# A change to a kernel

A Trainium2 kernel in raw Bass. Each change is traced through the code before it is run; then its result is given, and at the end why.

## The inputs

From the reference program:

~~~python
kernel_name = 'mk_sandwich_d2_jaxref_r8_7b5e5b'
~~~

The reference program's inputs, by name, type and shape:

~~~text
L0_attn_x: float32 [8, 256, 128]
L0_attn_w_qkv: float32 [384, 128]
L0_attn_w_out: float32 [128, 128]
L0_attn_b_out: float32 [128]
L0_attn_norm_g: float32 [1, 16, 1, 1]
L0_attn_norm_b: float32 [1, 16, 1, 1]
L0_ffn_Wqkv: float32 [6, 128, 3072]
L0_ffn_q_scale: float32 [6, 64]
L0_ffn_k_scale: float32 [6, 64]
L0_ffn_Wo: float32 [6, 1024, 128]
L0_ffn_ln_g: float32 [6, 128]
L0_ffn_ln_b: float32 [6, 128]
L0_ffn_W1: float32 [6, 128, 682]
L0_ffn_b1: float32 [6, 682]
L0_ffn_W2: float32 [6, 341, 128]
L0_ffn_b2: float32 [6, 128]
L1_attn_Wq: float32 [128, 128]
L1_attn_Wk: float32 [128, 128]
L1_attn_Wv: float32 [128, 128]
L1_attn_Wo: float32 [128, 128]
L1_attn_rel_emb: float32 [32, 16]
L1_ffn_gate_w: float32 [128, 8]
L1_ffn_gate_b: float32 [8]
L1_ffn_w1: float32 [8, 128, 512]
L1_ffn_b1: float32 [8, 512]
L1_ffn_w2: float32 [8, 512, 128]
L1_ffn_b2: float32 [8, 128]
~~~

## The kernel

This version passes the check below. Parts that the changes do not touch are left out, as marked.

~~~python
from contextlib import ExitStack
import concourse.bass as bass
from concourse import mybir
from concourse.alu_op_type import AluOpType as ALU
ACT = mybir.ActivationFunctionType
F32 = mybir.dt.float32
BF16 = mybir.dt.bfloat16
AX = mybir.AxisListType.X
P = 128
B, S, DIM, H = 8, 256, 128, 16
TOK = B * S
DEPTH = 6
ITEMS = DEPTH * B
DH = 64
PAIRS = H // 2
WIN = 32
NW = S // WIN
FF = int(DIM * 4 * 2 / 3)
FFR = FF - 2 * P
HD = DIM // H
NE, EF = 8, 512
# ... lines 22 to 28 stand in the diff
    COL[_name] = (NCONST, NCONST + _width)
    NCONST += _width
EARLY = COL["rot"][0]
LN_S1 = 0
LN_S2 = LN_S1 + 3 * (B // 2)
# ... lines 34 to 37 left out
def unit_b(j):
    return LN_S1 + (3 * j + 2 if j < B // 2 - 1 else 3 * j + 1)
# ... lines 40 to 48 stand in the diff
        eng.wait_ge(s, value)
def build(nc, a, out):
    ctx = ExitStack()
    with ctx:
        def sb(name, shape, dt=F32):
            return ctx.enter_context(nc.sbuf_tensor(name, shape, dt))
        def sem(name):
            return ctx.enter_context(nc.semaphore(name))
        bank = [ctx.enter_context(nc.psum_tensor(f"bank{i}", [P, 512], F32)) for i in range(5)]
        obank = ctx.enter_context(nc.psum_tensor("obank", [P, 2, 512], F32))
        lnbank = ctx.enter_context(nc.psum_tensor("lnbank", [P, 512], F32))
        vbank = lnbank
        cst = sb("cst", [P, NCONST])
        cbf = sb("cbf", [P, P + 2 * 512], BF16)
        def const(name):
            return cst[:, COL[name][0]:COL[name][1]]
        ident, onesm, blk = const("ident"), const("onesm"), const("blk")
        ident_bf = cbf[:, 0:P]
# ... lines 67 to 73 stand in the diff
        lnt = sb("lnt", [P, 512])
        lnv = sb("lnv", [P, 4])
        lnr = sb("lnr", [P, 4])
        wqk = sb("wqk", [P, 2 * H * DH])
        wv = sb("wv", [P, H * DH])
        wo = sb("wo", [P, PAIRS, DIM])
        w1 = sb("w1", [P, 2 * FF])
        w2 = sb("w2", [P, 3, DIM])
        lng = sb("lng", [P, DEPTH])
        lnb = sb("lnb", [P, DEPTH])
        b2c = sb("b2c", [P, DEPTH])
        b1a = sb("b1a", [P, 3, DEPTH])
# ... lines 86 to 102 stand in the diff
        mx = sb("mx", [P, 2, PAIRS])
        sh = sb("sh", [P, 2, 512])
        px = sb("px", [P, 2, 512])
        pT = sb("pT", [P, 2, 512])
        rd = sb("rd", [P, 2, PAIRS])
        ao = sb("ao", [P, 2, 512])
        aoT = sb("aoT", [P, PAIRS, S])
        ge = sb("ge", [P, 3, S])
        hT = sb("hT", [P, 3, S])
        vflat = vp[:, :, :, :].rearrange("p w q n -> p (w q n)")
# ... lines 113 to 119 stand in the diff
        s1nr, s1qg, s1o, s1y = (aoTf[:, 512 * i:512 * i + 512] for i in range(4))
        s1kv = rotf[:, 1024:2048].rearrange("p (i n) -> p i n", i=4)
        s1bd = rotf[:, 2048:2560].rearrange("p (c n) -> p c n", c=4)
        s1bv = rotf[:, 2560:2562]
# ... lines 124 to 162 left out
        ysq = sh[:, 1, :]
        yn = px[:, 0, :]
# ... lines 165 to 171 stand in the diff
        stored = sem("stored")
        vp_cleared = sem("vp_cleared")
        cleared, tab_done, masks_cast = sem("cleared"), sem("tab_done"), sem("masks_cast")
        ln_mean, ln_d, ln_sq, ln_var, ln_eps, ln_rstd, ln_wide, ln_done = (
            sem("ln_" + n) for n in ("mean", "d", "sq", "var", "eps", "rstd", "wide", "done"))
        s1 = {n: sem("s1_" + n) for n in ("wt", "wts", "xt", "x", "qkv", "sb", "g", "bd", "u", "pr", "n2",
                                          "n2m", "nr", "rn", "qg", "o", "os", "y", "ys", "x1")}
        z_ready = sem("z_ready")
# ... lines 180 to 188 stand in the diff
        o_full, rd_done, ao_done = sem("o_full"), sem("rd_done"), sem("ao_done")
        z1_done, xf_ready, ffn_in = sem("z1_done"), sem("xf_ready"), sem("ffn_in")
        ge_done, h_done = sem("ge_done"), sem("h_done")
        s3 = {n: sem("s3_" + n) for n in ("w", "proj", "part", "qk", "qm", "v", "full", "add", "mx", "px", "pn", "rdn",
                                          "ptf", "pts", "pv", "ot", "y", "ys", "u", "ub")}
        x2_ready, x3_ready = sem("x2_ready"), sem("x3_ready")
        s4 = {n: sem("s4_" + n) for n in ("gate", "xc", "xt", "xts", "d", "ex", "hf", "relu", "of", "ofr", "om", "acc",
# ... lines 196 to 202 left out
        def _(sp):
# ... lines 204 to 208 left out
            for col, name in enumerate(("L0_attn_norm_g", "L0_attn_norm_b")):
                per_head = a[name].rearrange("o h c d -> h (o c d)")
                sp.dma_start(nrm[:, col:col + 1], bass.AP(per_head.tensor, 0, [[1, H], [0, HD], [1, 1]])).then_inc(ld_s1, 16)
            sp.dma_start(relv[:, :], a["L1_attn_rel_emb"]).then_inc(ld_const, 16)
            sp.dma_start(work[:, 2], a["window_masks"].rearrange("p (r n) -> p r n", r=2)).then_inc(ld_tables, 16)
            sp.dma_start(cst[:, EARLY:], a["consts"][:, EARLY:]).then_inc(ld_tables, 16)
# ... lines 215 to 224 stand in the diff
                sp.dma_start(wo[:, :, :], a["L0_ffn_Wo"][l].rearrange("(c p) n -> p c n", p=P)).then_inc(ld_o, 16)
            def load_w1(l):
                sp.dma_start(w1[:, :], a["L0_ffn_W1"][l]).then_inc(ld_w1, 16)
# ... lines 228 to 235 stand in the diff
            load_w1(0)
            load_w2(0)
            for t, name in ((lng, "L0_ffn_ln_g"), (lnb, "L0_ffn_ln_b"), (b2c, "L0_ffn_b2")):
                sp.dma_start(t[:, :], a[name].rearrange("l p -> p l"), allow_slow_non_contiguous=True).then_inc(ld_vec, 16)
            for half, t in ((0, b1a), (1, b1g)):
                for c in range(3):
                    n = P if c < 2 else FFR
                    lo = half * FF + c * P
                    sp.dma_start(t[0:n, c, :], a["L0_ffn_b1"][:, lo:lo + n].rearrange("l p -> p l"), allow_slow_non_contiguous=True).then_inc(ld_vec, 16)
# ... lines 245 to 252 left out
            def load_xs(t, b, odd):
                wait(sp, z_ready, t + 1)
# ... lines 255 to 294 stand in the diff
                layer(l, False, False)
            layer(DEPTH - 1, False, True)
            sp.wait_ge(p_full, 8 * ITEMS)
# ... lines 298 to 300 left out
            src = a["L1_attn_Wo"].rearrange("(g j d) n -> j d g n", g=4, j=4)
# ... lines 302 to 314 left out
        def _(pe):
            def ln_mean_pe(src, w, u, b=lnbank):
                wait(pe, ln_done, u)
                nc.tensor.matmul(b[:, 0:w], onesm, src, start=True, stop=True).then_inc(ln_mean, 1)
            def ln_var_pe(w, u, b=lnbank):
                pe.wait_ge(ln_sq, u + 1)
                for i in range(w // P):
                    mm = nc.tensor.matmul(b[:, 2 * i:2 * i + 2], lnsq[:, i * P:i * P + P], onesm[:, 0:2], start=True, stop=True)
                mm.then_inc(ln_var, 1)
            def ln_wide_pe(w, u, b=lnbank):
                pe.wait_ge(ln_rstd, u + 1)
                for i in range(w // P):
                    mm = nc.tensor.matmul(b[:, i * P:i * P + P], lnr[:, i:i + 1].broadcast_to([P, P]), ident,
                                          start=True, stop=True)
                mm.then_inc(ln_wide, 1)
# ... lines 330 to 388 left out
                    nc.tensor.matmul(obank[:, 1, :], blk, s1pr, start=True, stop=True).then_inc(s1["n2"], 1)
# ... lines 390 to 400 left out
            for j in range(B // 2 + 1):
                for slot in range(9):
                    if j < B // 2:
# ... lines 404 to 427 stand in the diff
            def values(i, w, odd):
                if w == 0:
                    pe.wait_ge(ld_v, (i // B) * 16 + 16)
                wait(pe, v_done, 8 * i + 2 * w)
                for o in range(2):
                    mm = nc.tensor.matmul(vbank[64 * o:64 * o + 64, :], xs[:, odd, (2 * w + 1) * WIN:(2 * w + 3) * WIN],
# ... lines 434 to 446 stand in the diff
                        lo = r * P + w * WIN
                        keys = kT[:, 4 * g + q, :, lo:lo + 2 * WIN].rearrange("p o (s j) -> p o s j", s=2)
                        mm = nc.tensor.matmul(s[WIN * w:WIN * w + WIN, q * P:q * P + P], qT[:, 4 * g + q, lo:lo + WIN],
                                              keys if w % 2 else keys[:, :, ::-1, :], start=False, stop=True,
                                              skip_group_check=True)
                mm.then_inc(sc_full, 1)
            def turn_probs(i, k):
                pe.wait_ge(px_done, 4 * i + k + 1)
                wait(pe, pt_done, 8 * i + PT_PROBS[k])
                for q in range(4):
                    mm = nc.tensor.transpose(bank[4][:, q * P:q * P + P], px[:, k % 2, q * P:q * P + P], ident)
                mm.then_inc(pt_full, 1)
            def weigh(i, k):
# ... lines 460 to 464 left out
                for q in range(4):
                    for w in range(4):
                        mm = nc.tensor.matmul(obank[WIN * w:WIN * w + WIN, q // 2, (q % 2) * VB:(q % 2) * VB + VB],
                                              pT[:, k % 2, q * P + w * WIN:q * P + w * WIN + WIN],
                                              vp[:, 4 * r + w, 4 * g + q, :], start=True, stop=True)
                mm.then_inc(o_full, 1)
            def turn_out(i, k):
                pe.wait_ge(ao_done, 4 * i + k + 1)
                pe.wait_ge(pt_done, 8 * i + PT_OUT[k])
# ... lines 474 to 559 stand in the diff
            step(2, 0, True, True, True, False)
# ... lines 561 to 709 left out
        def _(act):
            def ln_sq_act(w, u):
                act.wait_ge(ln_d, u + 1)
                nc.scalar.activation(lnsq[:, 0:w], lnd[:, 0:w], ACT.Square).then_inc(ln_sq, 1)
# ... lines 714 to 724 left out
            def attend1(j, slot):
# ... lines 726 to 734 left out
                if slot == 5:
                    act.wait_ge(s1["o"], j + 1)
                    for bb in range(2):
                        last = nc.scalar.activation(s1o[:, bb * 256:bb * 256 + 256], obank[:, 0, bb * 256:bb * 256 + 256],
                                                    ACT.Identity, bias=s1bv[:, bb:bb + 1], scale=nrm[:, 0:1])
                    last.then_inc(s1["os"], 1)
# ... lines 741 to 745 left out
            for j in range(B // 2 + 1):
                for slot in range(9):
# ... lines 748 to 772 stand in the diff
                    last = nc.scalar.copy(qT[:, pairs, r * P:r * P + P], src)
                else:
                    lo = WIN + r * P
                    nc.scalar.copy(kT[0:64, pairs, 0, lo:lo + P], src[0:64])
                    last = nc.scalar.copy(kT[64:P, pairs, 1, lo:lo + P], src[64:P])
                last.then_inc(t_done, 1)
            def exps(i, k):
                act.wait_ge(sh_done, 4 * i + k + 1)
                wait(act, pt_full, 8 * i + (PT_PROBS[k - 2] + 1 if k >= 2 else PT_PROBS[k + 2] - 7))
                nc.scalar.activation(px[:, k % 2, :], sh[:, k % 2, :], ACT.Exp).then_inc(px_done, 1)
            def take_probs(i, k):
                act.wait_ge(pt_full, 8 * i + PT_PROBS[k] + 1)
                wait(act, o_full, 4 * i + k - 1)
                nc.scalar.copy(pT[:, k % 2, :], bank[4][:, :]).then_inc(pt_done, 1)
            def take_out(i, k):
                r, g = k // 2, k % 2
                act.wait_ge(pt_full, 8 * i + PT_OUT[k] + 1)
                if k == 0:
                    wait(act, po_full, i)
                nc.scalar.copy(aoT[:, 4 * g:4 * g + 4, r * P:r * P + P],
                               bank[4][:, :].rearrange("p (a n) -> p a n", a=4)).then_inc(pt_done, 1)
# ... lines 794 to 840 stand in the diff
            step(1, 1, True, True, False, False)
# ... lines 842 to 929 left out
        def _(dve):
            tt, red = nc.vector.tensor_tensor, nc.vector.tensor_reduce
            def ln_d_dve(src, w, u, b=lnbank):
                dve.wait_ge(ln_mean, u + 1)
                tt(lnd[:, 0:w], src, b[:, 0:w], ALU.subtract).then_inc(ln_d, 1)
            def ln_eps_dve(w, u, b=lnbank):
                dve.wait_ge(ln_var, u + 1)
                nc.vector.tensor_scalar(lnv[:, 0:w // P], b[:, 0:2 * (w // P)].rearrange("p (i o) -> p i o", o=2)[:, :, 0],
                                        1e-5, None, ALU.add).then_inc(ln_eps, 1)
            def ln_out_dve(dst, w, u, b=lnbank):
                dve.wait_ge(ln_wide, u + 1)
                tt(dst, lnd[:, 0:w], b[:, 0:w], ALU.mult).then_inc(ln_done, 1)
# ... lines 942 to 989 left out
                    nc.vector.tensor_scalar(s1n2, obank[:, 1, :], 1e-24, None, ALU.max).then_inc(s1["n2m"], 1)
# ... lines 991 to 1006 left out
            nc.vector.tensor_copy(maskv, work[:, 2]).then_inc(masks_cast, 1)
            dve.wait_ge(ld_vec, 16 * 11)
            rotc = const("rot").rearrange("p (k r d) -> p k r d", k=4, r=2)
            for k in range(2):
                scale = scales[:, k, :, :]
                tt(tab[:, :, 2 * k, :, :], rotc[:, 2 * k].unsqueeze(1).broadcast_to([P, DEPTH, 2, DH]),
# ... lines 1013 to 1044 stand in the diff
                wait(dve, px_done, 4 * i + k - 1)
                tt(heads(sh[:, k % 2, :]), heads(bank[b][:, :]), mx[:, k % 2, :].unsqueeze(2).broadcast_to([P, PAIRS, DH]),
                   ALU.subtract).then_inc(sh_done, 1)
            def divide_out(i, k):
                b = k % 2
                dve.wait_ge(o_full, 4 * i + k + 1)
                o = obank[:, :, 0:2 * VB].rearrange("p c (h n) -> p c h n", n=DH + 1)
                nc.vector.reciprocal(rd[:, b, :].rearrange("p (c h) -> p c h", c=2), o[:, :, :, DH]).then_inc(rd_done, 1)
                dve.wait_ge(rd_done, 4 * i + k + 1)
                wait(dve, pt_full, 8 * i + (PT_OUT[k - 2] + 1 if k >= 2 else PT_OUT[k + 2] - 7))
                tt(ao[:, b, :].rearrange("p (c h n) -> p c h n", c=2, h=4), o[:, :, :, 0:DH],
                   rd[:, b, :].rearrange("p (c h) -> p c h", c=2).unsqueeze(3).broadcast_to([P, 2, 4, DH]),
                   ALU.mult).then_inc(ao_done, 1)
            def add_attention(i):
                dve.wait_ge(po_full, i + 1)
                z = Z[:, i % B, :]
# ... lines 1061 to 1111 stand in the diff
            step(3, 1, True, True, True)
            with dve.Fori(4, ITEMS - 1, 2) as t:
# ... lines 1114 to 1277 left out
        @block.gpsimd
        def _(pool):
# ... lines 1280 to 1312 stand in the diff
            step(3, 1, True, True, True)
            with pool.Fori(4, ITEMS - 1, 2) as t:
# ... lines 1315 to 1323 left out
            for k in (0, 2):
                src = s3w[:, k * P:k * P + P].rearrange("p (h o d) -> p h o d", o=2, d=HD // 2)
                dst = s3w[:, k * P + P:k * P + 2 * P].rearrange("p (h o d) -> p h o d", o=2, d=HD // 2)
                nc.gpsimd.tensor_scalar(dst[:, :, 0, :], src[:, :, 1, :], -1.0, None, ALU.mult)
                last = nc.gpsimd.tensor_copy(dst[:, :, 1, :], src[:, :, 0, :])
# ... lines 1329 to 1373 left out
def constants():
# ... lines 1375 to 1383 left out
    half = np.arange(0, DH, 2, dtype=f)
# ... lines 1385 to 1390 left out
    scale = base[None, :] ** power[:, None]
    scale = np.concatenate([scale, scale], -1).astype(f)
    sign = np.where(np.arange(DH) < DH // 2, -1.0, 1.0).astype(f)
    cos, sin = np.cos(freqs), np.sin(freqs)
    inv = f(1.0) / scale
    rot = np.stack([cos * scale * f(8), sin * scale * sign * f(8), cos * inv, sin * inv * sign])
# ... lines 1397 to 1400 left out
    cos, sin, down = np.cos(emb), np.sin(emb), f(1.0 / math.sqrt(HD))
# ... lines 1402 to 1407 left out
    c["onehot"][bucket, np.arange(384)] = 1.0
    c["onehot"][:, dist < 0] = 0.0
    c["neg"] = np.tile(np.where(dist < 0, -1e9, 0.0).astype(f), (P, 1))
    e = np.arange(NE)
# ... lines 1412 to 1418 stand in the diff
    def own_first(m):
        return np.concatenate([m[:, WIN:], m[:, :WIN]], 1)
    tile = np.tile(np.concatenate([own_first(hidden), hidden] * 2, 0), (1, PAIRS))
    first = tile.copy()
    first[0:WIN] = np.tile(own_first(np.where(key < 0, -1e30, hidden)), (1, PAIRS))
# ... lines 1424 to 1444 left out
~~~

## The check

Each version is built for the chip and then run in the instruction-level simulator with its race detector on. The run must end, and the outputs must be finite and agree with the reference within bounds. A version can fail by a data race, a semaphore race, a deadlock, NaN or inf, wrong values, a read of memory that it has not written, or a refusal by the build. The simulator fills memory that was never written with NaN and refuses most reads of bytes that still belong to an earlier tile.

## Change 1, to the kernel above

~~~diff
--- before.py
+++ after.py
@@ -22,7 +22,7 @@
 VB = 2 * (DH + 1)
 KW = WIN + S
 WIDTHS = [("ident", P), ("onesm", P), ("blk", P), ("headm", H), ("onehot", 384), ("neg", 384), ("ones", WIN),
-          ("mhalf", PAIRS), ("rot", 4 * 2 * DH), ("rope", 4 * S), ("lower", NE * NE), ("upper", NE * NE)]
+          ("mhalf", H), ("rot", 4 * 2 * DH), ("rope", 4 * S), ("lower", NE * NE), ("upper", NE * NE)]
 COL = {}
 NCONST = 0
 for _name, _width in WIDTHS:
@@ -40,9 +40,9 @@
 JOBS = [job for n in range(0, H, 4)
         for job in ((0, range(n, n + 4)), (1, range(n, n + 2)), (1, range(n + 2, n + 4)))]
 NJ = len(JOBS)
-SC_BANK = (3, 2, 2, 3)
-PT_PROBS = (0, 1, 4, 5)
-PT_OUT = (2, 3, 6, 7)
+LAG = 4
+PT_PROBS = (0, 2, 4, 6)
+PT_OUT = (1, 3, 5, 7)
 GATE_OPS, TAIL_OPS = 13, 6
 def wait(eng, s, value):
     if not isinstance(value, int) or value > 0:
@@ -67,7 +67,8 @@
         maskv = cbf[:, P:].rearrange("p (r n) -> p r n", r=2)
         X = sb("X", [P, B, S])
         Z = sb("Z", [P, B, S])
-        work = sb("work", [P, 4, 2, 512])
+        qk = sb("qk", [P, 16, 512])
+        work = qk[:, 8:16, :].rearrange("p (k a) n -> p k a n", k=4)
         xin = work[:, 0:2].rearrange("p k a (i m) -> p (k a i) m", m=DIM)
         lnd = sb("lnd", [P, 512])
         lnsq = sb("lnsq", [P, 512])
@@ -86,17 +87,15 @@
         b1g = sb("b1g", [P, 3, DEPTH])
         scales = sb("scales", [P, 2, DEPTH, DH])
         tab = sb("tab", [P, DEPTH, 4, 2, DH])
-        touch = sb("touch", [P, 8])
         xs = sb("xs", [P, 2, KW])
         xf = sb("xf", [P, S])
-        sq = work[:, 0]
-        n2 = sb("n2", [P, 2, PAIRS])
-        n2m = sb("n2m", [P, 2, PAIRS])
-        rn = sb("rn", [P, 2, PAIRS])
+        n2 = sb("n2", [P, 2, H])
+        n2m = sb("n2m", [P, 2, H])
+        rn = sb("rn", [P, 2, H])
         qn = work[:, 1]
         t1 = work[:, 2]
         t2 = work[:, 3]
-        rot = sb("rot", [P, 8, 512])
+        rot = qk[:, 0:8, :]
         qT = sb("qT", [P, PAIRS, S])
         kT = sb("kT", [P, PAIRS, 2, KW])
         vp = sb("vp", [P, NW, PAIRS, VB])
@@ -113,7 +112,11 @@
         qTf = qT[:, :, :].rearrange("p a t -> p (a t)")
         aoTf = aoT[:, :, :].rearrange("p a t -> p (a t)")
         kTf = kT[:, :, :, :].rearrange("p a b t -> p (a b t)")
-        rotf = rot[:, :, :].rearrange("p c n -> p (c n)")
+        rotf = rot.rearrange("p c n -> p (c n)")
+        def square_of(c):
+            return 8 + 2 * ((c // 2) % 2) + c % 2
+        def swapped_of(c):
+            return 12 + 2 * ((c // 2) % 2) + c % 2
         w1raw = rotf[:, 0:512].rearrange("p (c m) -> p c m", c=4)
         w1t = rotf[:, 512:1024]
         s1xn, s1q, s1pr, s1n2 = (qTf[:, 512 * i:512 * i + 512] for i in range(4))
@@ -165,7 +168,8 @@
         outs = px[:, 1, :]
         ld_tables = sem("ld_tables")
         ld_const, ld_x, ld_s1, ld_vec = sem("ld_const"), sem("ld_x"), sem("ld_s1"), sem("ld_vec")
-        ld_q, ld_k, ld_v = sem("ld_q"), sem("ld_k"), sem("ld_v")
+        ld_qk = [[sem(f"ld_{n}{half}") for half in range(2)] for n in "qk"]
+        ld_v = sem("ld_v")
         ld_o, ld_w1, ld_w2 = sem("ld_o"), sem("ld_w1"), sem("ld_w2")
         ld_s3, ld_s4, ld_gate = sem("ld_s3"), sem("ld_s4"), sem("ld_gate")
         rel_in = sem("rel_in")
@@ -180,9 +184,9 @@
         xs_ready = sem("xs_ready")
         p_full, v_full, t_full = sem("p_full"), sem("v_full"), sem("t_full")
         v_even = [sem("v_even0"), sem("v_even1")]
-        raw_done, v_done, t_done = sem("raw_done"), sem("v_done"), sem("t_done")
+        v_done, t_done = sem("v_done"), sem("t_done")
         sq_done, n2_done, n2_raw, rn_done = sem("sq_done"), sem("n2_done"), sem("n2_raw"), sem("rn_done")
-        qn_done, t1_done, t2_done, rot_done = sem("qn_done"), sem("t1_done"), sem("t2_done"), sem("rot_done")
+        parts_done, sum_done, rot_done = sem("parts_done"), sem("sum_done"), sem("rot_done")
         sc_full, po_full, hd_full, ct_full = sem("sc_full"), sem("po_full"), sem("hd_full"), sem("ct_full")
         mx_done, sh_done, px_done = sem("mx_done"), sem("sh_done"), sem("px_done")
         pt_full, pt_done = sem("pt_full"), sem("pt_done")
@@ -215,10 +219,9 @@
             for k, name in enumerate(("L0_ffn_q_scale", "L0_ffn_k_scale")):
                 sp.dma_start(scales[:, k, :, :].rearrange("p l d -> p (l d)"),
                              a[name].rearrange("l d -> (l d)").partition_broadcast(P)).then_inc(ld_vec, 16)
-            def load_q(l):
-                sp.dma_start(wqk[:, 0:H * DH], a["L0_ffn_Wqkv"][l, :, 0:H * DH]).then_inc(ld_q, 16)
-            def load_k(l):
-                sp.dma_start(wqk[:, H * DH:2 * H * DH], a["L0_ffn_Wqkv"][l, :, H * DH:2 * H * DH]).then_inc(ld_k, 16)
+            def load_qk(l, kind, half):
+                lo = kind * H * DH + half * 512
+                sp.dma_start(wqk[:, lo:lo + 512], a["L0_ffn_Wqkv"][l, :, lo:lo + 512]).then_inc(ld_qk[kind][half], 16)
             def load_v(l):
                 sp.dma_start(wv[:, :], a["L0_ffn_Wqkv"][l, :, 2 * H * DH:3 * H * DH]).then_inc(ld_v, 16)
             def load_o(l):
@@ -228,8 +231,9 @@
             def load_w2(l):
                 sp.dma_start(w2[:, 0:2, :], a["L0_ffn_W2"][l, 0:2 * P, :].rearrange("(c p) n -> p c n", p=P)).then_inc(ld_w2, 16)
                 sp.dma_start(w2[0:FFR, 2, :], a["L0_ffn_W2"][l, 2 * P:FF, :]).then_inc(ld_w2, 16)
-            load_q(0)
-            load_k(0)
+            for half in range(2):
+                for kind in range(2):
+                    load_qk(0, kind, half)
             load_v(0)
             sp.wait_ge(cleared, 1)
             load_o(0)
@@ -255,40 +259,48 @@
                 wait(sp, v_full, 4 * t - 4)
                 sp.dma_start(xs[0:64, odd, WIN:KW], Z[0:64, b, :]).then_inc(xs_ready, 16)
                 sp.dma_start(xs[64:P, odd, WIN + 1:KW], Z[64:P, b, 0:S - 1]).then_inc(xs_ready, 16)
-            def spread_values(t, j):
-                sp.wait_ge(v_done, 8 * t + 2 * j + 2)
-                for slot, w in ((0, 2 * j), (1, 2 * j + 2)):
-                    for o in range(2):
-                        if w < NW:
-                            rows = slice(64 * o + WIN * slot, 64 * o + WIN * slot + WIN)
-                            sp.dma_start(vp[rows, w].rearrange("p q n -> p (q n)"),
-                                         vp[rows, 2 * j + 1].rearrange("p q n -> p (q n)")).then_inc(v_even[w // 4], 16)
+            def spread_values(t, j, slot):
+                w = 2 * j + 2 * slot
+                for o in range(2):
+                    rows = slice(64 * o + WIN * slot, 64 * o + WIN * slot + WIN)
+                    sp.dma_start(vp[rows, w].rearrange("p q n -> p (q n)"),
+                                 vp[rows, 2 * j + 1].rearrange("p q n -> p (q n)")).then_inc(v_even[w // 4], 16)
             def layer(l, first, last):
                 for n in range(B):
                     t = l * B + n
-                    spread_values(t, 0)
+                    sp.wait_ge(v_done, 8 * t + 2)
+                    spread_values(t, 0, 0)
+                    spread_values(t, 0, 1)
                     if n == B - 1 and not last:
-                        sp.wait_ge(p_full, 8 * t + 6)
-                        load_q(l + 1)
+                        for kind in range(2):
+                            sp.wait_ge(p_full, 8 * t + 5 + kind)
+                            load_qk(l + 1, kind, 0)
                     if n < B - 1 or not last:
                         load_xs(t + 1, (n + 1) % B, (n + 1) % 2)
-                    spread_values(t, 1)
+                    sp.wait_ge(v_done, 8 * t + 4)
+                    spread_values(t, 1, 0)
+                    wait(sp, o_full, 4 * t)
+                    spread_values(t, 1, 1)
                     if n == B - 1 and not last:
-                        sp.wait_ge(p_full, 8 * t + 8)
-                        load_k(l + 1)
-                    if n == 0 and not first:
-                        sp.wait_ge(po_full, t)
-                        load_o(l)
+                        for kind in range(2):
+                            sp.wait_ge(p_full, 8 * t + 7 + kind)
+                            load_qk(l + 1, kind, 1)
                     if n == 1 and not first:
                         sp.wait_ge(hd_full, 3 * t - 3)
                         load_w1(l)
                         sp.wait_ge(ct_full, t - 1)
                         load_w2(l)
-                    spread_values(t, 2)
+                    sp.wait_ge(v_done, 8 * t + 6)
+                    spread_values(t, 2, 0)
+                    spread_values(t, 2, 1)
                     if n == B - 1 and not last:
                         sp.wait_ge(v_full, 4 * t + 4)
                         load_v(l + 1)
-                    spread_values(t, 3)
+                    if n == 0 and not first:
+                        sp.wait_ge(po_full, t)
+                        load_o(l)
+                    sp.wait_ge(v_done, 8 * t + 8)
+                    spread_values(t, 3, 0)
             load_xs(0, 0, 0)
             layer(0, True, False)
             with sp.Fori(1, DEPTH - 1) as l:
@@ -404,24 +416,23 @@
                         attend1(j, slot)
                     norm_units(j, slot)
             def projection(t, s, odd):
-                r, kind, half = s // 4, (s // 2) % 2, s % 2
+                r, half, kind = s // 4, (s // 2) % 2, s % 2
                 if s == 0:
                     pe.wait_ge(xs_ready, 32 * t + 32)
-                    pe.wait_ge(ld_q, (t // B) * 16 + 16)
-                if s == 2:
-                    pe.wait_ge(ld_k, (t // B) * 16 + 16)
-                wait(pe, t_done, 8 * t + s - 2)
-                if isinstance(t, int) and (t, s) == (0, 2):
-                    pe.wait_ge(raw_done, 1)
+                if s < 4:
+                    pe.wait_ge(ld_qk[kind][half], (t // B) * 16 + 16)
+                wait(pe, t_done, 8 * t + s - LAG)
+                if isinstance(t, int) and t == 0 and 2 <= s <= LAG:
+                    pe.wait_ge(parts_done, s - 1)
                 lo = kind * H * DH + half * 512
                 nc.tensor.matmul(bank[s % 2][:, :], xs[:, odd, WIN + r * P:WIN + r * P + P], wqk[:, lo:lo + 512],
                                  start=True, stop=True).then_inc(p_full, 1)
             def turn(i, c, s, last=False):
-                pe.wait_ge(rot_done, 8 * i + c + 1)
-                if last:
+                pe.wait_ge(rot_done, 4 * i + c // 2 + 1)
+                if last and s >= 1:
                     pe.wait_ge(t_done, 8 * i + c - 1)
                 else:
-                    pe.wait_ge(raw_done, 8 * i + c + 2)
+                    pe.wait_ge(parts_done, 8 * i + min(c + LAG, 8))
                 for q in range(4):
                     mm = nc.tensor.transpose(bank[(s + 1) % 2][:, q * P:q * P + P], rot[:, c, q * P:q * P + P], ident)
                 mm.then_inc(t_full, 1)
@@ -434,13 +445,11 @@
                                           wv[:, :].rearrange("p (a o d) -> p o a d", o=2, d=DH)[:, o],
                                           start=True, stop=True)
                 mm.then_inc(v_full, 1)
-            def scores(i, k, *free):
+            def scores(i, k):
                 r, g = k // 2, k % 2
-                if g == 0:
-                    pe.wait_ge(t_done, 8 * i + 4 * r + 4)
-                for bank_free, count in free:
-                    wait(pe, bank_free, count)
-                s = bank[SC_BANK[k]]
+                pe.wait_ge(t_done, 8 * i + 2 * k + 2)
+                wait(pe, sh_done, 4 * i + k)
+                s = bank[3]
                 nc.tensor.matmul(s[:, :], ident_bf, maskv[:, r, :], start=True, stop=False, skip_group_check=True)
                 for q in range(4):
                     for w in range(4):
@@ -474,86 +483,68 @@
                 for q in range(4):
                     mm = nc.tensor.transpose(bank[4][:, q * P:q * P + P], ao[:, k % 2, q * P:q * P + P], ident)
                 mm.then_inc(pt_full, 1)
-            def project_out(i, part, next_scores):
-                if part == 0:
-                    pe.wait_ge(pt_done, 8 * i + 8)
-                    pe.wait_ge(ld_o, (i // B) * 16 + 16)
-                    if next_scores:
-                        pe.wait_ge(sh_done, 4 * i + 6)
-                for c in range(4 * part, 4 * part + 4):
+            def project_out(i):
+                pe.wait_ge(pt_done, 8 * i + 8)
+                pe.wait_ge(ld_o, (i // B) * 16 + 16)
+                pe.wait_ge(z_ready, B + i)
+                for c in range(PAIRS):
                     mm = nc.tensor.matmul(bank[2][:, 0:S], wo[:, c, :], aoT[:, c, :], start=(c == 0), stop=(c == PAIRS - 1))
-                if part == 1:
-                    mm.then_inc(po_full, 1)
-            def hidden(i, c, next_scores):
+                mm.then_inc(po_full, 1)
+            def hidden(i, c):
                 if c == 0:
                     pe.wait_ge(ffn_in, i + 1)
                     pe.wait_ge(ld_w1, (i // B) * 16 + 16)
-                if c == 2:
-                    pe.wait_ge(h_done, 3 * i + 1)
-                elif next_scores:
-                    pe.wait_ge(sh_done, 4 * i + 7 + c)
-                elif c == 1:
-                    pe.wait_ge(z_ready, B + i)
+                else:
+                    pe.wait_ge(h_done, 3 * i + c)
                 n = P if c < 2 else FFR
                 for half in range(2):
-                    mm = nc.tensor.matmul(bank[2 + c % 2][0:n, half * S:half * S + S], w1[:, half * FF + c * P:half * FF + c * P + n],
+                    mm = nc.tensor.matmul(bank[2][0:n, half * S:half * S + S], w1[:, half * FF + c * P:half * FF + c * P + n],
                                           lnt[:, S:2 * S], start=True, stop=True)
                 mm.then_inc(hd_full, 1)
-            def contract(i, next_scores):
+            def contract(i):
                 pe.wait_ge(h_done, 3 * i + 3)
                 pe.wait_ge(ld_w2, (i // B) * 32 + 32)
-                if next_scores:
-                    pe.wait_ge(sh_done, 4 * i + 9)
                 for c in range(3):
-                    mm = nc.tensor.matmul(bank[3][:, 0:S], w2[:, c, :], hT[:, c, :], start=(c == 0), stop=(c == 2))
+                    mm = nc.tensor.matmul(bank[2][:, 0:S], w2[:, c, :], hT[:, c, :], start=(c == 0), stop=(c == 2))
                 mm.then_inc(ct_full, 1)
             def step(t, odd, p0, p1, p2, p3=True):
                 i, f = t - 1, t - 2
                 for s in range(8):
                     if p0:
                         projection(t, s, odd)
-                    if s in (4, 5, 6) and p2:
-                        hidden(f, s - 4, p1)
-                    if s == 1 and p2:
-                        pe.wait_ge(xf_ready, f + 1)
-                        pe.wait_ge(z_ready, B + f)
-                        ln_mean_pe(xf[:, :], S, LN_S2 + f, bank[3])
-                    if s == 0 and p2:
-                        project_out(f, 1, p1)
-                    if s == 2 and p1:
-                        scores(i, 2, (sh_done, 4 * i + 2), (z1_done, i))
+                    if s in (0, 2, 4) and p1:
+                        scores(i, s // 2 + 1)
                     if s == 6 and p0:
-                        scores(t, 0, (sh_done, 4 * t), *([(h_done, 3 * f + 2)] if p2 else []))
-                    if s == 7 and p0:
-                        scores(t, 1, (sh_done, 4 * t - 1), *([(h_done, 3 * f + 3)] if p2 else []))
-                    if s >= 2 and p0:
-                        turn(t, s - 2, s)
-                    if s < 2 and p1:
-                        turn(i, s + 6, s, s == 1 and not p0)
-                    if s == 3 and p1:
-                        scores(i, 3, (ln_done, LN_S2 + i) if p2 else (sh_done, 4 * i + 1))
-                    if s == 5 and p0:
-                        values(t, 1, odd)
-                    if s in (0, 1, 4, 5) and p1:
-                        weigh(i, (0, 1, 0, 0, 2, 3)[s])
-                    if s in (0, 3, 4) and p1:
-                        turn_probs(i, (1, 0, 0, 2, 3)[s])
-                    if s in (1, 2, 5, 6) and p1:
-                        turn_out(i, (0, 0, 1, 0, 0, 2, 3)[s])
-                    if s == 1 and p2:
-                        ln_var_pe(S, LN_S2 + f, bank[3])
-                    if s == 7 and p2:
-                        contract(f, p0)
-                    if s in (3, 7) and p0:
+                        scores(t, 0)
+                    if s in (3, 5, 7) and p0:
                         values(t, s // 2 - 1, odd)
                     if s == 1 and p1:
                         values(i, 3, 1 - odd)
-                    if s == 2 and p2:
-                        ln_wide_pe(S, LN_S2 + f, bank[3])
+                    if s in (4, 5, 6) and p2:
+                        hidden(f, s - 4)
+                    if s == 7 and p2:
+                        contract(f)
+                    if s % 2 == 1 and p1:
+                        turn_out(i, s // 2)
+                    if s in (1, 3, 5) and p1:
+                        turn_probs(i, s // 2 + 1)
                     if s == 7 and p0:
                         turn_probs(t, 0)
-                    if s == 7 and p1:
-                        project_out(i, 0, p0)
+                    if s >= LAG and p0:
+                        turn(t, s - LAG, s)
+                    if s < LAG and p1:
+                        turn(i, s + 8 - LAG, s, not p0)
+                    if s % 2 == 0 and p1:
+                        weigh(i, s // 2)
+                    if s == 0 and p2:
+                        project_out(f)
+                    if s == 1 and p2:
+                        pe.wait_ge(xf_ready, f + 1)
+                        ln_mean_pe(xf[:, :], S, LN_S2 + f, bank[2])
+                    if s == 2 and p2:
+                        ln_var_pe(S, LN_S2 + f, bank[2])
+                    if s == 3 and p2:
+                        ln_wide_pe(S, LN_S2 + f, bank[2])
             pe.wait_ge(masks_cast, 1)
             step(0, 0, True, False, False, False)
             step(1, 1, True, True, False, False)
@@ -748,25 +739,23 @@
                     if j < B // 2:
                         attend1(j, slot)
                     norm_units(j, slot)
-            def take_raw(t, s):
+            def squares(t, s):
                 act.wait_ge(p_full, 8 * t + s + 1)
-                wait(act, n2_raw, 8 * t + s - 1)
-                nc.scalar.activation(sq[:, s % 2, :], bank[s % 2][:, :], ACT.Square).then_inc(sq_done, 1)
-                wait(act, t_full, 8 * t + s - 7)
-                nc.scalar.copy(rot[:, s, :], bank[s % 2][:, :]).then_inc(raw_done, 1)
-            def take_values(i, j, odd):
+                wait(act, n2_raw, 4 * t + s // 2 - 1)
+                nc.scalar.activation(qk[:, square_of(s), :], bank[s % 2][:, :], ACT.Square).then_inc(sq_done, 1)
+            def take_values(i, j):
                 act.wait_ge(v_full, 4 * i + j + 1)
-                if j < 2:
-                    wait(act, o_full, 4 * i - 2 + 2 * j)
-                src = vbank[64 * odd:64 * odd + 64, :].rearrange("p (a d) -> p a d", d=DH)
-                cols = slice(odd * (DH + 1), odd * (DH + 1) + DH)
-                lo = 64 * odd
-                nc.scalar.copy(vp[lo:lo + 64, 2 * j + 1, :, cols], src).then_inc(v_done, 1)
+                if j < 3:
+                    wait(act, o_full, 4 * i - 2 + j)
+                for o in (1, 0):
+                    lo = 64 * o
+                    src = vbank[lo:lo + 64, :].rearrange("p (a d) -> p a d", d=DH)
+                    cols = slice(o * (DH + 1), o * (DH + 1) + DH)
+                    nc.scalar.copy(vp[lo:lo + 64, 2 * j + 1, :, cols], src).then_inc(v_done, 1)
             def take_turned(i, c, s):
-                r, kind, half = c // 4, (c // 2) % 2, c % 2
+                r, half, kind = c // 4, (c // 2) % 2, c % 2
                 act.wait_ge(t_full, 8 * i + c + 1)
-                if c in (0, 2):
-                    wait(act, sc_full, 4 * i - 2 + c)
+                wait(act, sc_full, 4 * i + half - (3 if c in (0, 2) else 1))
                 src = bank[(s + 1) % 2][:, :].rearrange("p (a n) -> p a n", a=4)
                 pairs = slice(4 * half, 4 * half + 4)
                 if kind == 0:
@@ -794,47 +783,41 @@
             def gelu(i, c):
                 n = P if c < 2 else FFR
                 act.wait_ge(hd_full, 3 * i + c + 1)
-                nc.scalar.activation(ge[0:n, c, :], bank[2 + c % 2][0:n, S:2 * S], ACT.Gelu,
+                nc.scalar.activation(ge[0:n, c, :], bank[2][0:n, S:2 * S], ACT.Gelu,
                                      bias=b1g[0:n, c, bass.ds(i // B, 1)]).then_inc(ge_done, 1)
             def step(t, odd, p0, p1, p2, p3=True):
                 i, f = t - 1, t - 2
                 for s in range(8):
                     if p0:
-                        take_raw(t, s)
-                    if s == 3 and p1:
-                        exps(i, 2)
+                        squares(t, s)
+                    if s in (3, 5, 7) and p0:
+                        take_values(t, s // 2 - 1)
+                    if s == 1 and p1:
+                        take_values(i, 3)
+                    if s == 2 and p2:
+                        ln_sq_act(S, LN_S2 + f)
+                    if s in (5, 6) and p2:
+                        gelu(f, s - 4)
+                    if s % 2 == 1 and p1:
+                        take_out(i, s // 2)
+                    if s in (1, 3, 5) and p1:
+                        take_probs(i, s // 2 + 1)
                     if s == 7 and p0:
+                        take_probs(t, 0)
+                    if s >= LAG and p0:
+                        take_turned(t, s - LAG, s)
+                    if s < LAG and p1:
+                        take_turned(i, s + 8 - LAG, s)
+                    if s in (0, 2, 4) and p1:
+                        exps(i, s // 2 + 1)
+                    if s == 6 and p0:
                         exps(t, 0)
-                    if s >= 2 and p0:
-                        take_turned(t, s - 2, s)
-                    if s < 2 and p1:
-                        take_turned(i, s + 6, s)
-                    if s in (4, 5, 6) and p2:
-                        gelu(f, s - 4)
-                    if s == 0 and p2:
+                    if s == 1 and p2:
                         act.wait_ge(z1_done, f + 1)
                         nc.scalar.copy(xf[0:64, :], Z[0:64, f % B, :])
                         nc.scalar.copy(xf[64:P, 1:S], Z[64:P, f % B, 0:S - 1]).then_inc(xf_ready, 1)
-                    if s == 1 and p2:
-                        ln_sq_act(S, LN_S2 + f)
-                    if s in (4, 6) and p0:
-                        take_values(t, s // 2 - 2, 1)
-                    if s in (0, 2) and p1:
-                        take_values(i, s // 2 + 2, 1)
-                    if s in (0, 3, 4) and p1:
-                        take_probs(i, (1, 0, 0, 2, 3)[s])
-                    if s == 7 and p0:
-                        take_probs(t, 0)
-                    if s in (1, 2, 5, 6) and p1:
-                        take_out(i, (0, 0, 1, 0, 0, 2, 3)[s])
-                    if s == 3 and p1:
-                        exps(i, 3)
-                    if s == 7 and p0:
-                        exps(t, 1)
-                    if s in (3, 5, 7) and p0:
-                        take_values(t, s // 2 - 1, 0)
-                    if s == 1 and p1:
-                        take_values(i, 3, 0)
+                    if s == 4 and p2:
+                        gelu(f, 0)
             act.wait_ge(cleared, 1)
             act.wait_ge(ld_vec, 16 * 11)
             step(0, 0, True, False, False, False)
@@ -1013,32 +996,30 @@
                    scale.unsqueeze(2).broadcast_to([P, DEPTH, 2, DH]), ALU.mult)
                 for lo, other in ((0, DH // 2), (DH // 2, 0)):
                     last = tt(tab[:, :, 2 * k + 1, :, lo:lo + DH // 2],
-                              rotc[:, 2 * k + 1, :, lo:lo + DH // 2].unsqueeze(1).broadcast_to([P, DEPTH, 2, DH // 2]),
-                              scale[:, :, other:other + DH // 2].unsqueeze(2).broadcast_to([P, DEPTH, 2, DH // 2]), ALU.mult)
+                              rotc[:, 2 * k + 1, :, other:other + DH // 2].unsqueeze(1).broadcast_to([P, DEPTH, 2, DH // 2]),
+                              scale[:, :, lo:lo + DH // 2].unsqueeze(2).broadcast_to([P, DEPTH, 2, DH // 2]), ALU.mult)
             last.then_inc(tab_done, 1)
             dve.wait_ge(tab_done, 1)
             def heads(ap):
                 return ap.rearrange("p (h d) -> p h d", d=DH)
-            def norms(t, c):
+            def parts(t, c):
+                r, kind = c // 4, c % 2
                 dve.wait_ge(sq_done, 8 * t + c + 1)
-                red(n2[:, c % 2, :], heads(sq[:, c % 2, :]), AX, ALU.add).then_inc(n2_raw, 1)
-                dve.wait_ge(n2_raw, 8 * t + c + 1)
-                nc.vector.tensor_scalar(n2m[:, c % 2, :], n2[:, c % 2, :], 1e-24, None, ALU.max).then_inc(n2_done, 1)
-            def normalise(t, c):
-                r, kind = c // 4, (c // 2) % 2
-                dve.wait_ge(raw_done, 8 * t + c + 1)
-                dve.wait_ge(rn_done, 8 * t + c + 1)
-                tt(heads(qn[:, c % 2, :]), heads(rot[:, c, :]), rn[:, c % 2, :].unsqueeze(2).broadcast_to([P, PAIRS, DH]),
-                   ALU.mult).then_inc(qn_done, 1)
-                dve.wait_ge(qn_done, 8 * t + c + 1)
-                cos = tab[:, bass.ds(t // B, 1), 2 * kind, r, :].broadcast_to([P, PAIRS, DH])
-                tt(heads(t1[:, c % 2, :]), heads(qn[:, c % 2, :]), cos, ALU.mult).then_inc(t1_done, 1)
-            def rotated(t, c):
-                dve.wait_ge(t1_done, 8 * t + c + 1)
-                dve.wait_ge(t2_done, 8 * t + c + 1)
-                tt(rot[:, c, :], t1[:, c % 2, :], t2[:, c % 2, :], ALU.add).then_inc(rot_done, 1)
+                wait(dve, t_full, 8 * t + c - 7)
+                wait(dve, sum_done, 4 * t + c // 2 - 1)
+                both = slice(c, swapped_of(c) + 1, swapped_of(c) - c)
+                table = tab[:, bass.ds(t // B, 1), 2 * kind:2 * kind + 2, r, :].rearrange("p l o d -> p o l d")
+                tt(qk[:, both, :].rearrange("p o (h d) -> p o h d", d=DH),
+                   heads(bank[c % 2][:, :]).unsqueeze(1).broadcast_to([P, 2, PAIRS, DH]),
+                   table.broadcast_to([P, 2, PAIRS, DH]), ALU.mult).then_inc(parts_done, 1)
+            def norms(t, m):
+                lo = square_of(2 * m)
+                red(n2[:, m % 2, :], qk[:, lo:lo + 2, :].rearrange("p a (h d) -> p (a h) d", d=DH), AX, ALU.add).then_inc(n2_raw, 1)
+                dve.wait_ge(n2_raw, 4 * t + m + 1)
+                wait(dve, rn_done, 4 * t + m - 1)
+                nc.vector.tensor_scalar(n2m[:, m % 2, :], n2[:, m % 2, :], 1e-24, None, ALU.max).then_inc(n2_done, 1)
             def shift_scores(i, k):
-                b = SC_BANK[k]
+                b = 3
                 dve.wait_ge(sc_full, 4 * i + k + 1)
                 red(mx[:, k % 2, :], heads(bank[b][:, :]), AX, ALU.max).then_inc(mx_done, 1)
                 dve.wait_ge(mx_done, 4 * i + k + 1)
@@ -1061,51 +1042,45 @@
                 tt(z, z, bank[2][:, 0:S], ALU.add).then_inc(z1_done, 1)
             def scale_norm(i):
                 l = bass.ds(i // B, 1)
-                ln_out_dve(lnt[:, 0:S], S, LN_S2 + i, bank[3])
+                ln_out_dve(lnt[:, 0:S], S, LN_S2 + i, bank[2])
                 dve.wait_ge(ln_done, i + (LN_S2 + 1))
                 nc.vector.tensor_scalar(lnt[:, S:2 * S], lnt[:, 0:S], lng[:, l], lnb[:, l], ALU.mult, ALU.add).then_inc(ffn_in, 1)
             def gate(i, c):
                 l = bass.ds(i // B, 1)
                 n = P if c < 2 else FFR
                 dve.wait_ge(ge_done, 3 * i + c + 1)
-                nc.vector.scalar_tensor_tensor(out=hT[0:n, c, :], in0=bank[2 + c % 2][0:n, 0:S], scalar=b1a[0:n, c, l],
+                nc.vector.scalar_tensor_tensor(out=hT[0:n, c, :], in0=bank[2][0:n, 0:S], scalar=b1a[0:n, c, l],
                                                in1=ge[0:n, c, :], op0=ALU.add, op1=ALU.mult).then_inc(h_done, 1)
             def add_feed_forward(i):
                 dve.wait_ge(ct_full, i + 1)
                 z = Z[:, i % B, :]
-                nc.vector.scalar_tensor_tensor(out=z, in0=bank[3][:, 0:S], scalar=b2c[:, bass.ds(i // B, 1)], in1=z, op0=ALU.add,
+                nc.vector.scalar_tensor_tensor(out=z, in0=bank[2][:, 0:S], scalar=b2c[:, bass.ds(i // B, 1)], in1=z, op0=ALU.add,
                                                op1=ALU.add).then_inc(z_ready, 1)
             def step(t, odd, p0, p1, p2, p3=True):
                 i, f = t - 1, t - 2
                 for s in range(8):
+                    if s == 0 and p3:
+                        add_feed_forward(t - 3)
+                    if s == 1 and p2:
+                        add_attention(f)
+                    if s == 3 and p2:
+                        ln_eps_dve(S, LN_S2 + f, bank[2])
+                    if s == 4 and p2:
+                        scale_norm(f)
                     if s in (5, 6, 7) and p2:
                         gate(f, s - 5)
-                    if s == 1 and p2:
-                        ln_d_dve(xf[:, :], S, LN_S2 + f, bank[3])
+                    if p0:
+                        parts(t, s)
                     if s == 2 and p2:
-                        ln_eps_dve(S, LN_S2 + f, bank[3])
-                    if s >= 1 and p0:
-                        normalise(t, s - 1)
-                    if s == 0 and p1:
-                        normalise(i, 7)
-                    if s == 0 and p2:
-                        add_attention(f)
-                    if p0:
-                        norms(t, s)
-                    if s in (0, 1, 4, 5) and p1:
-                        divide_out(i, (0, 1, 0, 0, 2, 3)[s])
-                    if s in (2, 3) and p1:
-                        shift_scores(i, s)
-                    if s in (6, 7) and p0:
-                        shift_scores(t, s - 6)
-                    if s == 0 and p3:
-                        add_feed_forward(t - 3)
-                    if s >= 1 and p0:
-                        rotated(t, s - 1)
-                    if s == 0 and p1:
-                        rotated(i, 7)
-                    if s == 2 and p2:
-                        scale_norm(f)
+                        ln_d_dve(xf[:, :], S, LN_S2 + f, bank[2])
+                    if s in (0, 2, 4) and p1:
+                        shift_scores(i, s // 2 + 1)
+                    if s == 6 and p0:
+                        shift_scores(t, 0)
+                    if s % 2 == 1 and p0:
+                        norms(t, s // 2)
+                    if s % 2 == 0 and p1:
+                        divide_out(i, s // 2)
             step(0, 0, True, False, False, False)
             step(1, 1, True, True, False, False)
             step(2, 0, True, True, True, False)
@@ -1280,33 +1255,31 @@
             tt = nc.gpsimd.tensor_tensor
             nc.gpsimd.memset(vp[:, :, :, :], 0.0).then_inc(vp_cleared, 1)
             pool.wait_ge(ld_const, 32)
-            def inverse_norms(t, c):
-                pool.wait_ge(n2_done, 8 * t + c + 1)
-                tt(rn[:, c % 2, :], n2m[:, c % 2, :], const("mhalf"), ALU.pow).then_inc(rn_done, 1)
-            def sines(t, c):
-                r, kind = c // 4, (c // 2) % 2
-                pool.wait_ge(qn_done, 8 * t + c + 1)
-                tt(touch[:, c:c + 1], const("mhalf")[:, 0:1], const("mhalf")[:, 0:1], ALU.mult)
-                swapped = qn[:, c % 2, :].rearrange("p (h o d) -> p h o d", o=2, d=DH // 2)[:, :, ::-1, :]
-                sin = tab[:, bass.ds(t // B, 1), 2 * kind + 1, r, :].rearrange("p l (o d) -> p l o d", o=2)\
-                    .broadcast_to([P, PAIRS, 2, DH // 2])
-                tt(t2[:, c % 2, :].rearrange("p (h o d) -> p h o d", o=2, d=DH // 2), swapped, sin, ALU.mult).then_inc(t2_done, 1)
+            def rotate(t, m):
+                pair = rot[:, 2 * m:2 * m + 2, :]
+                lo = swapped_of(2 * m)
+                pool.wait_ge(parts_done, 8 * t + 2 * m + 2)
+                halves = "p a (h o d) -> p (a h) o d"
+                direct = pair.rearrange(halves, o=2, d=DH // 2)
+                swapped = qk[:, lo:lo + 2, :].rearrange(halves, o=2, d=DH // 2)[:, :, ::-1, :]
+                tt(direct, direct, swapped, ALU.add).then_inc(sum_done, 1)
+                pool.wait_ge(n2_done, 4 * t + m + 1)
+                tt(rn[:, m % 2, :], n2m[:, m % 2, :], const("mhalf"), ALU.pow).then_inc(rn_done, 1)
+                pool.wait_ge(sum_done, 4 * t + m + 1)
+                pool.wait_ge(rn_done, 4 * t + m + 1)
+                whole = pair.rearrange("p a (h d) -> p (a h) d", d=DH)
+                tt(whole, whole, rn[:, m % 2, :].unsqueeze(2).broadcast_to([P, H, DH]), ALU.mult).then_inc(rot_done, 1)
             def inverse_deviations(w, u):
                 pool.wait_ge(ln_eps, u + 1)
                 tt(lnr[:, 0:w // P], lnv[:, 0:w // P], const("mhalf")[:, 0:w // P], ALU.pow).then_inc(ln_rstd, 1)
             for u in range(LN_S1, LN_S2):
                 inverse_deviations(512, u)
-            pool.wait_ge(tab_done, 1)
             def step(t, odd, p0, p1, p2, p3=True):
-                for s in range(8):
-                    if s == 2 and p2:
+                for m in range(4):
+                    if p0:
+                        rotate(t, m)
+                    if m == 0 and p2:
                         inverse_deviations(S, t - 2 + LN_S2)
-                    if s >= 1 and p0:
-                        sines(t, s - 1)
-                    if s == 0 and p1:
-                        sines(t - 1, 7)
-                    if p0:
-                        inverse_norms(t, s)
             step(0, 0, True, False, False, False)
             step(1, 1, True, True, False, False)
             step(2, 0, True, True, True, False)
@@ -1412,7 +1385,7 @@
     c["lower"] = np.tile((e[None, :] < e[:, None]).astype(f).reshape(1, -1), (P, 1))
     c["upper"] = np.tile((e[None, :] > e[:, None]).astype(f).reshape(1, -1), (P, 1))
     c["ones"] = np.ones((P, WIN), f)
-    c["mhalf"] = np.full((P, PAIRS), -0.5, f)
+    c["mhalf"] = np.full((P, H), -0.5, f)
     packed = np.concatenate([c[n].astype(f) for n, _ in WIDTHS], 1)
     q, key = np.arange(WIN)[:, None], np.arange(2 * WIN)[None, :] - WIN
     hidden = np.where((key > q) | (key < q - WIN), -1e30, 0.0)
~~~

### Trace

1. Hunks in order.
- `mhalf` grows from 8 to 16 columns. `SC_BANK` goes; `LAG = 4` and new `PT_PROBS`/`PT_OUT` appear.
- `qk` [P,16,512] takes over `rot` (slots 0-7) and `work` (slots 8-15). `n2`, `n2m` and `rn` widen to H; `touch` goes.
- `square_of` and `swapped_of` index `qk`.
- `ld_qk` gives four load semaphores. `parts_done` and `sum_done` replace `raw_done`, `qn_done`, `t1_done`, `t2_done`.
- SP: `load_qk`, `spread_values` per slot, a new order of loads.
- PE: `projection`, `turn`, `scores` (bank 3 only), `project_out`/`hidden`/`contract` (bank 2), and `step` order.
- ACT: `squares`, `take_values`, `take_turned`, `step` order.
- DVE: sine table, `parts`, `norms` on pairs, banks, `step` order.
- Pool: `rotate` replaces `inverse_norms`/`sines`.

2. Space and slices. `qk` is 32 KiB per partition, equal to old `work` plus `rot`. `slice(c, swapped_of(c) + 1, swapped_of(c) - c)`: c=0 gives 0 and 12; c=2 gives 2 and 14; c=4 gives 4 and 12; c=7 gives 7 and 15. `square_of` gives 8,9,10,11 and repeats. No slot is shared between squares and swapped products.

3. Sine table. The product is now formed at the source position and moved afterwards by `[:, :, ::-1, :]`. The sine must therefore come from the other half and the scale from the own half, which is what `rotc[... other ...]` times `scale[... lo ...]` gives. Values agree.

4. Reuse of `qk` slots. `parts(t,c)` waits `t_full >= 8t+c-7`, which is the turn of (t-1,c), so `rot` slot c is free. It waits `sum_done >= 4t+c//2-1`, so the swapped pair two back has been read. `squares` waits `n2_raw >= 4t+s//2-1`, the reduction two pairs back. All close.

5. Pool. `tt(direct, direct, swapped)` waits for both parts of the pair; the multiply waits `sum_done` and `rn_done`. `rn` slot m%2 is rewritten behind the multiply that read it, since `rotate` of the pair between waits for its own `sum_done` and `rn_done`, which come after that multiply on Pool. SBUF operands only. Closed.

6. Scores on bank 3. `scores(i,k)` waits `sh_done >= 4i+k`, so the previous occupant is shifted. Its `t_done >= 8i+2k+2` matches s order r, half, kind: k=1 needs c=2,3, count 4. Closed.

7. Bank 2. Project_out(f), then ln at s=1..3, hidden at 4..6, contract at 7. `z_ready >= B+f` holds back project_out until item f-1's add; `xf_ready` follows `z1_done`; `hidden(1)` waits `h_done 3i+1`. Closed, and DVE `gate` at s=5..7 comes after ACT `gelu` at 4..6, so no cycle.

8. Banks 0 and 1. `projection(t,s)` writes `bank[s % 2]`; `turn(t,s-4)` at slot s writes `bank[(s + 1) % 2]`, which holds projection s-1. The reader of that projection on DVE is `parts(t,s-1)`. For s=4..7, c+LAG = s, so the wait is `parts_done >= 8t+s`: exactly `parts(t,s-1)`. Good.

9. Slots 0..3, where c = s+4 belongs to item i=t-1. At s=0, c=4: the wait is 8i+8, covering `parts(i,7)`, the last user of bank 1. At s=1, c=5: bank 0 holds projection(t,0); its reader completes at count 8t+1 = 8i+9, yet `min(c + LAG, 8)` gives 8i+8. Question: does something else order `parts(t,0)` before this turn?

10. At s=1 PE first runs `turn_out(i,0)`, which waits `ao_done >= 4i+1`. DVE issues `divide_out(i,0)` at s=0 behind `parts(t,0)`. The Trainium skill calls the VectorE queue strict FIFO, and says the next op normally starts only after the pipe empties. So `parts(t,0)` has read bank 0. `squares(t,0)` precedes `take_turned(i,4,0)` on ACT, which projection(t,1) waits for. This slot closes by another route.

11. At s=2, c=6: `turn(i,6,2)` writes bank[1], which holds projection(t,1). The required count is 8i+10; the wait asks 8i+8. What PE waited for before it includes:
- s=1: `turn_out(i,0)`: ao_done 4i+1 (DVE slot 0).
- s=1: `values(i,3)`: v_done 8i+6 (ACT).
- s=1: `turn_probs(i,1)`: px_done 4i+2, pt_done 8i+2 (ACT; its score source is DVE slot 0).
- s=1: `ln_mean_pe`: xf_ready, from z1_done of `add_attention(f)`, which DVE issues before `parts(t,1)`.
- s=2: `projection(t,2)`: t_done 8i+6, i.e. `take_turned(i,5,1)`, behind `squares(t,1)` on ACT only.
- s=2: `scores(i,2)`: t_done 8i+6, sh_done 4i+2, i.e. `shift_scores(i,1)`, DVE slot 0.
- the turn: rot_done 4i+4, from `rotate(i,3)`, which concerns item i.
None of them follows `parts(t,1)`, a DVE slot 1 instruction. `ln_var_pe` stands behind the turn.

12. Does a chain through ACT reach it? ACT at slots 0 and 1 waits p_full, n2_raw up to 4t-1, v_full, o_full, pt_full, po_full, t_full, sc_full, sh_done 4i+2 and z1_done. n2_raw 4t+1, which would follow `parts(t,1)`, is first asked by `squares(t,4)`. No chain.

13. Concrete first trip: step(1,...), i=0. PE may write the transpose of chunk 6 into bank 1 once parts_done is 8, while `parts(1,1)` needs the projection there and increments to 10. Both touch bank 1 on all quadrants. The Trainium skill says two engines on one bank and quadrant collide, reads included, so this is a PSUM conflict too. At s=3, `turn_out(i,1)` waits ao_done 4i+2 behind `parts(t,2)`, so c=7 closes; c=6 stays open, and projection(t,3) into bank 1 lacks the order as well.

14. Tail: `last and s >= 1` waits `t_done 8i+c-1`; no projections intervene there. The loads `load_qk` wait p_full 8t+5+kind for half 0 and 8t+7+kind for half 1, matching s=4..7. The waits in `weigh` for `v_even` are among lines left out.

15. Weighing. No cycle shows, and weaker waits create none. Values could also be spoiled if the transpose lands early, but the missing order on bank 1 exists on every schedule in step(1) and would be reported first. The forecast is a data race between PE `turn(i,6,2)` and DVE `parts(t,1)`.

Verdict before the run: it fails with a data race (chance of passing: 6 in 100).

### Result

The version failed with a data race.

~~~text
PsumBankConflict: PSUM bank conflict (core 0): PE WRITE(bank1) and the earlier DVE READ(bank1) both use PSUM bank 1, partitions 0-31, and nothing orders them: the earlier instruction is DVE instruction #105 and engine PE is only synchronized with DVE instructions through #104.
Prior Instruction I-7179 : DVE TensorTensor wait:S[sum_done]>=3 out=[dt.float32@qk_set+512:[[8192, 128], [6144, 2], [1, 512]]] in=[dt.float32@bank1_set:[[512, 128], [0, 2], [1, 512]], dt.float32@tab_set+256:[[3072, 128], [128, 2], [0, 8], [1, 64]]] op=AluOpType.mult  update:S[parts_done]++1
Current Instruction I-1355 :  PE Matmult wait:S[parts_done]>=8 out=[dt.float32@bank1_set:[[512, 128], [1, 128]]] in=[dt.float32@cst_set:[[2880, 128], [1, 128]], dt.float32@qk_set+3072:[[8192, 128], [1, 128]]] start_tensor_calc=True stop_tensor_calc=True is_transpose=True tile_size=(128, 128) tile_position=(0, 0) 
~~~

## Trying a fix

Steps 11 and 13 found this. The message's PE instruction I-1355, waiting `parts_done` >= 8, is `turn(0,6,2)`; the DVE read I-7179 of bank1 is `parts(1,1)`, which brings the count to 10. The repair must ask 8i + c + `LAG` without the cap.

~~~diff
--- before.py
+++ after.py
@@ -433,5 +433,5 @@
                     pe.wait_ge(t_done, 8 * i + c - 1)
                 else:
-                    pe.wait_ge(parts_done, 8 * i + min(c + LAG, 8))
+                    pe.wait_ge(parts_done, 8 * i + c + LAG)
                 for q in range(4):
                     mm = nc.tensor.transpose(bank[(s + 1) % 2][:, q * P:q * P + P], rot[:, c, q * P:q * P + P], ident)
~~~

At slots 0 to 3 the wait becomes 8t + s, exactly `parts(t, s - 1)`, the last reader of the bank; slots 4 to 7 keep their counts. The tail asks 8i + 8 at slot 0 and `t_done` afterwards, so it never waits for missing projections. Of PE's work, each awaited `parts` needs only what is issued before the turn, so no cycle is expected. A second fault hidden in the reordered loads or left-out waits is the main risk. Chance of passing: 84 in 100.

The patched version passed the check.

The run confirms that `8 * i + c + LAG` clears the reported conflict and hides no second fault from this check; the patched version was not run on a chip. The patch cures the fault by waiting for the bank's reader. At c=4 the count is unchanged, and c=5 and c=7 were already covered by `turn_out`, so the order gained is at c=6. It gives up only the unsafe overlap there and keeps the rest of the change.

## Why change 1 failed

The rule comes from the Trainium skill's PSUM page: two engines on one bank and quadrant must be ordered, reads included. Before the change, `raw_done, 8 * i + c + 2` had no clamp and protected the ACT copy that then read the projection. By that page an overlap on a chip raises `PSUM_COLLISION` and can spoil the read; an early transpose would also overwrite the projection. Whether the timing lets them meet was not run.

The trace in hindsight. The forecast was right. Step 11 decided it, and step 13 named the exact pair and bank. The message bears out the chain search of steps 11 and 12. Step 13's second gap, `projection(t,3)` into bank 1, is closed in the patched version without an edit of its own, because the repaired turn stands before it on PE. Step 14 left the `v_even` waits in `weigh` open as left out; the passing run raises nothing there.

To carry over. When an item's late turns share banks with the next item's first projections, check that the reader count in each wait carries on past the item boundary. A `min(..., 8)` clamp drops exactly those readers, and each clamped slot needs its own chain traced, since some may be covered by other waits.
